# A change to a kernel

A Trainium2 kernel in raw Bass for eight cores. Each change is traced through the code before it is run; then its result is given, and at the end why.

## The inputs

From the reference program:

~~~python
kernel_name = 'mk_sandwich_d1_jaxref_2048_765626'
def setup_inputs(seed: int = 0):
    np.random.seed(seed)
    _w = jnp.asarray
    def _L0_attn_setup():
        import jax, jax.numpy as jnp
        import numpy as np
        D_MODEL = 2048
        N_HEADS = 16
        HEAD_DIM = D_MODEL // N_HEADS
        B, T = (2, 2048)
        key = jax.random.key(seed)
        ks = jax.random.split(key, 9)
        s = 0.02
        x = jax.random.normal(ks[0], (B, T, D_MODEL), dtype=jnp.float32)
        Wq = jax.random.normal(ks[1], (N_HEADS, D_MODEL, HEAD_DIM), dtype=jnp.float32) * s
        bq = jax.random.normal(ks[2], (N_HEADS, HEAD_DIM), dtype=jnp.float32) * s
        Wk = jax.random.normal(ks[3], (N_HEADS, D_MODEL, HEAD_DIM), dtype=jnp.float32) * s
        bk = jax.random.normal(ks[4], (N_HEADS, HEAD_DIM), dtype=jnp.float32) * s
        Wv = jax.random.normal(ks[5], (N_HEADS, D_MODEL, HEAD_DIM), dtype=jnp.float32) * s
        bv = jax.random.normal(ks[6], (N_HEADS, HEAD_DIM), dtype=jnp.float32) * s
        Wo = jax.random.normal(ks[7], (D_MODEL, D_MODEL), dtype=jnp.float32) * s
        bo = jax.random.normal(ks[8], (D_MODEL,), dtype=jnp.float32) * s
        return {'x': x, 'Wq': Wq, 'bq': bq, 'Wk': Wk, 'bk': bk, 'Wv': Wv, 'bv': bv, 'Wo': Wo, 'bo': bo}
    _L0_attn_in = _L0_attn_setup()
    def _L0_ffn_setup():
        import jax, jax.numpy as jnp
        import numpy as np
        EPS = 1e-07
        def per_token_quant_int8(x, eps=EPS):
            absmax = jnp.max(jnp.abs(x), axis=-1, keepdims=True)
            scale = jnp.maximum(absmax, eps) / 127.0
            q = jnp.clip(jnp.round(x / scale), -128, 127).astype(jnp.int8)
            return (q, scale)
        key = jax.random.key(seed)
        k1, k2, k3, k4 = jax.random.split(key, 4)
        B, S, IN, OUT = (4, 4096, 2048, 2048)
        x = jax.random.normal(k1, (B, S, IN), dtype=jnp.float32)
        weight = jax.random.randint(k2, (OUT, IN), -127, 128, dtype=jnp.int32).astype(jnp.int8)
        w_scale = jax.random.uniform(k3, (OUT, 1), dtype=jnp.float32) * 0.01 + 0.0001
        bias = jax.random.normal(k4, (OUT,), dtype=jnp.float32)
        return {'x': x, 'weight': weight, 'w_scale': w_scale, 'bias': bias}
    _L0_ffn_in = _L0_ffn_setup()
    _d = {
        "L0_attn_x": _L0_attn_in["x"],
        "L0_attn_Wq": _L0_attn_in["Wq"],
        "L0_attn_bq": _L0_attn_in["bq"],
        "L0_attn_Wk": _L0_attn_in["Wk"],
        "L0_attn_bk": _L0_attn_in["bk"],
        "L0_attn_Wv": _L0_attn_in["Wv"],
        "L0_attn_bv": _L0_attn_in["bv"],
        "L0_attn_Wo": _L0_attn_in["Wo"],
        "L0_attn_bo": _L0_attn_in["bo"],
        "L0_ffn_weight": _L0_ffn_in["weight"],
        "L0_ffn_w_scale": _L0_ffn_in["w_scale"],
        "L0_ffn_bias": _L0_ffn_in["bias"],
    }
    _x0 = _d["L0_attn_x"]
    _d["L0_attn_x"] = jax.random.normal(jax.random.fold_in(jax.random.key(seed), 1), (4, 4096, 2048), dtype=_x0.dtype)
    del _x0
    return _d
~~~

## The kernel

This version passes the check below. Parts that the changes do not touch are left out, as marked.

~~~python
import contextlib
import numpy as np
import ml_dtypes
import concourse.bass as bass
import concourse.mybir as mybir
from concourse.bass_utils import run_bass_kernel_spmd
F32 = mybir.dt.float32
BF16 = mybir.dt.bfloat16
I8 = mybir.dt.int8
ALU = mybir.AluOpType
AF = mybir.ActivationFunctionType
AX = mybir.AxisListType
LN_EPS = 1e-5
Q_EPS = 1e-7
ROUND = 12582912.0
T, C, H, D = 4096, 2048, 16, 128
NT = T // 128
KC = C // 128
NG = 4
SCALE = float(D) ** -0.5
LAG = 3
END = 10
RP = 16
SB = 10
V2_AT = 17
class Plan:
    def __init__(self, tiles, chunks, queries, jobs, rounds, copies, o_from, splits, combs):
        self.tiles, self.chunks, self.queries, self.jobs = tiles, chunks, queries, jobs
        self.rounds, self.copies = rounds, copies
        self.NK, self.NC = len(tiles), len(queries)
# ... lines 31 to 44 left out
        self.groups = [1 if ks[1][1] else 4 for ks in self.keys]
# ... lines 46 to 119 left out
    def bound_due(self, g):
        for h in (g // self.N + 1, g // self.N):
            i = g - (h - 1) * self.N
            if 1 <= h < H and i in self.bound_at:
                return h, self.bound_at[i]
        return None
    def comb_due(self, g):
        if g >= H * self.N:
            return (H - 1, self.NC - 1) if g == H * self.N + LAG + 3 else None
        for h in (g // self.N, g // self.N - 1):
            i = g - h * self.N
            if 0 <= h < H and i in self.comb_at:
                return h, self.comb_at.index(i)
        return None
    def split_due(self, g):
        for h in (g // self.N, g // self.N - 1):
            i = g - h * self.N
            if 0 <= h < H and i in self.split_at:
                return h, self.split_at.index(i)
        return None
    def sums_due(self, g):
        for late in (2, 0):
            u = g - LAG - late
            if 0 <= u < H * self.N and self.ends[u % self.N] and \
                    self.late[self.steps[u % self.N][0]] == late:
                return u
        return None
    def copy_due(self, g):
        for h in (g // self.N, g // self.N - 1):
            i = g - h * self.N
            if self.copies and 0 <= h < H and i in self.copies:
                return h, self.copies.index(i)
        return None
    def bounded_before(self, h, j):
        kind = self.jobs[j][0]
        before = [(g, i) for g in (h - 1, h) for i in self.bounds
                  if g >= 0 and self.bounds[i][0] == kind and (g, i) < (h, j)]
        return max(before) if before else None
    def xt(self, t, kc):
        a, n = next((a, n) for a, n in self.chunks if a <= t < a + n)
        return a * 128 * KC + kc * n * 128 + (t - a) * 128
    def frees(self, lo, hi):
        of = [j for j, (kind, c) in enumerate(self.jobs)
              for a, n in [(self.queries if kind == "q" else self.chunks)[c]]
              for x, m in self.chunks if x <= a < x + m
              if x * 128 * KC < hi and (x + m) * 128 * KC > lo]
        return max(of) if of else None
EVEN = [(0, 3), (3, 3), (6, 3), (9, 4), (13, 4), (17, 4)]
PLANS = [
    Plan(list(range(21)), EVEN, EVEN,
         [("q", 0), ("k", 5), ("k", 4), ("k", 3), ("q", 5), ("q", 4), ("q", 3),
          ("k", 0), ("k", 1), ("k", 2), ("q", 1), ("q", 2)],
         [[5, 4, 3], [0, 1, 2]], [6, 14, 21, 34, 51, 72], 30,
         [10, 15, 21, 34, 51, 72], [14, 19, 25, 38, 55, 78]),
    Plan(list(range(20, 32)) + list(range(20)),
         [(4 * c, 4) for c in range(8)],
         [(1, 3), (4, 4), (8, 4)],
         [("q", 0), ("k", 7), ("k", 6), ("k", 5), ("k", 4), ("k", 3),
          ("k", 0), ("k", 1), ("k", 2), ("q", 1), ("q", 2)],
         [[7, 6, 5, 4], [3, 0, 1, 2]], None, 46,
         [27, 55, 87], [30, 58, 90]),
]
NKM = max(p.NK for p in PLANS)
NQM = max(p.NQ for p in PLANS)
NCM = max(p.NC for p in PLANS)
KQ = max(p.NK + p.NQ for p in PLANS) * 128
SEMS = (["id_in", "const_in", "cst", "wqk0", "wqk1"]
        + ["wv%d%d" % (s, k) for s in range(2) for k in range(4)] + ["bv%d" % g for g in range(NG)]
        + ["x_in%d" % i for i in range(4)] + ["ws%d" % i for i in range(4)] + ["wc"]
        + ["bn_a", "sd_a", "rs_a", "nm_a", "ln_a", "tp_mm", "tp_ev"]
        + ["job_mm", "job_ev"] + ["vs%d" % i for i in range(4)] + ["vl0", "vl1"]
        + ["sq_ok", "misc_mm", "misc_rd", "kr_ok", "km_ok", "bt_ok", "pw_ok", "negb_ok"]
        + ["s_mm", "exp_ok", "mask_ok", "pv_mm", "den_mm", "hi_ok", "lo_ok", "rec_ok", "yc_ok", "y_ev"]
        + ["ys%d" % i for i in range(4)]
        + ["wo%d" % i for i in range(4)] + ["w8%d" % i for i in range(4)]
        + ["cw_in", "cf_in", "bo_in", "bo_a", "bo_ok", "yj0", "yj1", "xc0", "xc1", "xc2", "xc3"]
        + ["o_mm", "bn_o", "bn_c", "bn_l", "ag_a", "ag_c", "sd_c", "rs_c", "nm_c",
           "ln2", "x1_ok", "ln3", "am_ok", "sc_ok", "rc_ok", "qt_ok", "qn_ok", "qx0", "qx1",
           "f_mm", "f_ev", "fb_ok", "ln4", "res_ok", "tl_f", "tl_b", "ln5", "tl_ok",
           "out0", "out1", "out2", "out3", "out_l"])
class Seen:
    def __init__(self, eng, sems):
        self.eng, self.sems, self.top = eng, sems, {}
    def wait_ge(self, name, value):
        if value > self.top.get(name, 0):
            self.top[name] = value
            self.eng.wait_ge(self.sems[name], value)
def build_nc():
    nc = bass.Bass("TRN2", target_bir_lowering=False,
                   detect_race_conditions=False,
                   dynamic_dma_scratch_size=8192)
    def dram(name, shape, dtype, kind=None):
        return (nc.dram_tensor(name, shape, dtype, kind=kind) if kind else
                nc.dram_tensor(name, shape, dtype)).ap()
# ... lines 214 to 225 left out
    place = dram("place", [1, 1], mybir.dt.int32, "ExternalInput")
    out_t = dram("out", [NQM * 128, C], F32, "ExternalOutput")
    v_g = dram("v_g", [NG, T, 512], BF16)
    yt_h = dram("yt_h", [NQM, 128, H, 128], BF16)
    with contextlib.ExitStack() as top:
        S = {k: top.enter_context(nc.semaphore(k)) for k in SEMS}
        base = 8448
        area = base + 2 * KC * T
        KB = 1024
        def at(name, shape, dtype, off):
            return nc.alloc_sbuf_tensor_at(name, shape, dtype, offset=off)
        xT = at("xT", [128, KC * T], BF16, base)
        small = area
        tri = at("tri", [128, 128], BF16, small + 256)
        ident = at("ident", [128, 128], BF16, small)
        sel1 = at("sel1", [128, 128], BF16, small + 512)
        ones = at("ones", [128, 128], BF16, small + 768)
        sel2 = at("sel2", [128, 128], BF16, small + 1024)
        sel4 = at("sel4", [128, 128], BF16, small + 1280)
        bqk = at("bqk", [128, 2 * H], F32, small + 1536)
        bn6 = at("bn6", [128, 4, 6], F32, small + 1664)
        mv = at("mv", [128, 2], F32, small + 1760)
        c_sd = at("c_sd", [128, 1], F32, small + 1824)
        c_rs = at("c_rs", [128, 4], F32, small + 1856)
        c_nm = at("c_nm", [128, 4], F32, small + 1888)
        kr = at("kr", [128, 2], F32, small + 1920)
        kq4 = at("kq4", [128, 4], F32, small + 1952)
        km1 = at("km1", [128, 1], F32, small + 1984)
        km = at("km", [128, 2], F32, small + 2016)
        qm = at("qm", [128, NCM], F32, small + 2048)
        bt = at("bt", [128, 1], F32, small + 2080)
        pw = at("pw", [128, 1], F32, small + 2112)
        half = at("half", [128, 1], F32, small + 2144)
        negb = at("negb", [128, 2 * NCM], F32, small + 2496)
# ... lines 260 to 266 left out
        A = area + 3 * KB
        wv = [at("wv%d" % s, [128, KC, 512], BF16, A + 16 * KB * s) for s in range(2)]
        xin = [at("xin%d" % i, [128, C], F32, A + o * KB) for i, o in enumerate((32, 40, 48, 76))]
        stage = at("stage", [128, 4, 4 * 512], F32, base + 24 * KC * 128 * 2)
        mva = at("mva", [128, 2, 2], F32, small + 2880)
        warm = at("warm", [128, 1], F32, small + 2912)
        xln = at("xln", [128, 2, C], BF16, A + 56 * KB)
        vst = at("vst", [128, 4, 512], BF16, A + 64 * KB)
        bvb = at("bvb", [128, C], F32, A + 68 * KB)
        wqk = [at("wqk0", [128, 2, KC, 128], BF16, A + 76 * KB),
               at("wqk1", [128, 2, KC, 128], BF16, A + 68 * KB)]
        v_sb = [at("v_sb%d" % p, [128, NKM, 128], BF16, A + 8 * KB * p) for p in range(2)]
        kq = [at("kq0", [128, KQ], BF16, A + 32 * KB), at("kq1", [128, KQ], BF16, A + 16 * KB)]
        yT = at("yT", [128, 4, 512], BF16, A + 27 * KB)
        sqk = at("sqk", [128, 4, 512], BF16, A + 43 * KB)
        sqq = at("sqq", [128, 512], BF16, A + 47 * KB)
        hi = at("hi", [128, 512], BF16, A + 48 * KB)
        lo = at("lo", [128, 512], BF16, A + 49 * KB)
        P = at("P", [128, RP, 512], BF16, A + 50 * KB)
        rb = at("rb", [128, 512], F32, A + 66 * KB)
        even = PLANS[0].NK * 256
        ysb = [at("ysb%d" % p, [128, 512], F32, A + 8 * KB * p + even) for p in range(2)]
        x1 = [at("x1_0", [128, C], F32, A), at("x1_1", [128, C], F32, A + 56 * KB),
              at("x1_2", [128, C], F32, A + 24 * KB), at("x1_3", [128, C], F32, A + 8 * KB)]
        wrk = at("wrk", [128, C], F32, A + 16 * KB)
        yj = at("yj", [128, 2, H, 128], BF16, A + 32 * KB)
        bohl = at("bohl", [128, C], BF16, A + 40 * KB)
        qn = at("qn", [128, C], BF16, A + 44 * KB)
        fo = at("fo", [128, C], F32, A + 48 * KB)
        qx0 = at("qx0", [128, KC, 128], BF16, A + 64 * KB)
        late = base + 14 * KC * 512
        qx1 = [at("qx1_%d" % i, [128, KC, 128], BF16, late + 4 * KB * i) for i in range(2)]
        fo1 = at("fo1", [128, C], F32, late + 8 * KB)
# ... lines 300 to 305 left out
        with nc.psum_tensor("tp", [128, 4, 1024], BF16) as tp:
            pass
        ps = top.enter_context(nc.psum_tensor("ps", [128, 8, 512], F32))
        S_BANK, Y_BANK, DEN, MISC, JOB = 0, 2, 4, 5, 6
        def xt_cols(pl, t0, n, kc):
            o = pl.xt(t0, kc)
            return xT[:, o:o + n * 128]
        def xt_half(pl, t, u):
            n = (pl.xt(t, 1) - pl.xt(t, 0)) // 128
            o = pl.xt(t, 8 * u)
            first = next(a for a, m in pl.chunks if a <= t < a + m)
            o -= (t - first) * 128
            return xT[:, o:o + 8 * n * 128].rearrange("p (k n) -> p k n", n=n * 128)[
                :, :, (t - first) * 128:(t - first) * 128 + 128]
        def k_cols(pl, h, a, n):
            return kq[h % 2][:, a * 128:(a + n) * 128]
        def q_cols(pl, h, a, n):
            o = (pl.NK + a - pl.q0) * 128
            return kq[h % 2][:, o:o + n * 128]
        def wo_cols(n, kc):
            o = (7 - n) * KC * 512 + kc * 512
            return xT[:, o:o + 512]
        def w8_cols(n, kc):
            o = (3 - n) * KC * 512 + kc * 512
            return xT[:, o:o + 512]
        def qx(pl, j):
            return qx1[j - pl.NQ + 2] if j >= pl.NQ - 2 else qx0
        def ffn(pl, j):
            return fo1 if j == pl.NQ - 2 else fo
        def tile_order(pl):
            order = []
            for j in range(2, pl.NQ):
                order += [("o", j), ("f", j - 2)]
            return order + [("f", pl.NQ - 2), ("f", pl.NQ - 1)]
        def sync_program(sp, pl):
            w = Seen(sp, S)
            NK, NQ, NC, N = pl.NK, pl.NQ, pl.NC, pl.N
            def load_y(j):
                c = next(c for c, (a, m) in enumerate(pl.queries) if j < a - pl.q0 + m)
                if j >= 2:
                    w.wait_ge("o_mm", 4 * (j - 1))
                else:
                    w.wait_ge("s_mm", (H - 1) * N)
                for i in range(4):
                    w.wait_ge("ys%d" % i, 16 * len(range(i, (H - 1) * NC + c + 1, 4)))
                sp.dma_start(out=yj[:, j % 2, :, :], in_=yt_h[j, :, :, :]
                             ).then_inc(S["yj%d" % (j % 2)], 16)
            def load_xc(j):
                if j >= 4:
                    w.wait_ge("out%d" % (j % 4), 16 * (j // 4))
                if j == 0:
                    w.wait_ge("y_ev", H * NC - 1)
                t = pl.q0 + j
                sp.dma_start(out=x1[j % 4][:, :], in_=x_seq[t * 128:(t + 1) * 128, :]
                             ).then_inc(S["xc%d" % (j % 4)], 16)
            def transpose(j):
                w.wait_ge("qn_ok", j + 1)
                if j >= NQ - 2:
                    w.wait_ge("o_mm", 4 * NQ)
                elif j >= 1:
                    w.wait_ge("f_mm", 4 * j)
                else:
                    w.wait_ge("y_ev", H * NC)
                sp.dma_start_transpose(out=qx(pl, j)[:, :, :], in_=qn[:, :]
                                       ).then_inc(S["qx%d" % (j % 2)], 16)
            def load_x(t):
                if t >= 4:
                    w.wait_ge("ln_a", t - 3)
                sp.dma_start(out=xin[t % 4][:, :], in_=x_seq[t * 128:(t + 1) * 128, :]
                             ).then_inc(S["x_in%d" % (t % 4)], 16)
            def load_wv(grp, k):
                if grp == 1:
                    w.wait_ge("wc", k + 1)
                sp.dma_start(out=stage[:, k, :], in_=wv_p[grp, :, k * 2048:(k + 1) * 2048]
                             ).then_inc(S["ws%d" % k], 16)
            def store_v(g, t):
                n = pl.v_no[(g, t)]
                w.wait_ge("job_ev", pl.job_no[("v", g, t)] + 1)
                sp.dma_start(out=v_g[g, t * 128:(t + 1) * 128, :], in_=vst[:, n % 4, :]
                             ).then_inc(S["vs%d" % (n % 4)], 16)
            def load_bv(g):
                sp.dma_start(out=bvb[:, g * 512:(g + 1) * 512], in_=bv_b[:, g * 512:(g + 1) * 512]
                             ).then_inc(S["bv%d" % g], 16)
            load_x(0)
            sp.dma_start(out=ident[:, :], in_=masks_in[:, 0:128]).then_inc(S["id_in"], 16)
            load_wv(0, 0)
            load_wv(0, 1)
# ... lines 393 to 398 left out
            load_x(4)
            sp.dma_start(out=tri[:, :], in_=masks_in[:, 128:256]).then_inc(S["const_in"], 16)
            sp.dma_start(out=bqk[:, :], in_=bqk_cols).then_inc(S["const_in"], 16)
            for t in range(NK):
                if t + 5 < NK:
# ... lines 404 to 470 left out
        def load_v(sp, w, pl, h):
            g, p = h // 4, h % 2
            last = max(pl.v_no[(g, t)] for t in range(pl.NK))
            for i in range(4):
                w.wait_ge("vs%d" % i, 16 * len(range(i, last + 1, 4)))
            if h < 2:
                w.wait_ge("job_mm", pl.v_end[2])
            else:
                w.wait_ge("pv_mm", (h - 1) * pl.N)
            sp.dma_start(out=v_sb[p][:, 0:pl.NK, :],
                         in_=v_g[g, 0:pl.NK * 128, (h % 4) * 128:(h % 4) * 128 + 128]
                         .rearrange("(t p) d -> p t d", p=128)).then_inc(S["vl%d" % p], 16)
        def store_out(sp, w, j):
            w.wait_ge("res_ok", j + 1)
            sp.dma_start(out=out_t[j * 128:(j + 1) * 128, :], in_=x1[j % 4][:, :]
                         ).then_inc(S["out%d" % (j % 4)], 16)
        def gpsimd_program(g, pl):
            w = Seen(g, S)
            NC, N = pl.NC, pl.N
            def load_wv(grp, k):
                s = grp % 2
                g.dma_start(out=wv[s][:, 4 * k:4 * k + 4, :],
                            in_=wv_p[grp, :, k * 2048:(k + 1) * 2048]
                            ).then_inc(S["wv%d%d" % (s, k)], 16)
            def load_wqk(h):
                p = 0 if h == 0 else (h - 1) % 2
                if h == 1:
                    w.wait_ge("job_mm", pl.kq_end[0])
                if h == 2:
                    w.wait_ge("job_ev", pl.v_end[3])
                    for i in range(4):
                        w.wait_ge("vs%d" % i, 16 * len(range(i, NG * pl.NK, 4)))
                if h >= 3:
                    w.wait_ge("job_mm", pl.kq_end[h - 2])
                g.dma_start(out=wqk[p][:, 0, :, :], in_=wq_p[h, :, :]).then_inc(S["wqk%d" % p], 16)
                g.dma_start(out=wqk[p][:, 1, :, :], in_=wk_p[h, :, :]).then_inc(S["wqk%d" % p], 16)
# ... lines 507 to 533 left out
            for grp in range(2, NG):
                w.wait_ge("job_mm", pl.v_end[grp - 2])
                for k in range(4):
                    load_wv(grp, k)
            w.wait_ge("cst", 1)
            for c in bound_order:
                bound(0, c)
# ... lines 541 to 584 left out
        def tensor_program(pe, pl):
            w = Seen(pe, S)
            NK, NQ, NJ, NC, N = pl.NK, pl.NQ, pl.NJ, pl.NC, pl.N
            def transposes(t):
                w.wait_ge("ln_a", t + 1)
                for u in (2 * t, 2 * t + 1):
                    if u >= 4:
                        w.wait_ge("tp_ev", u - 3)
                    for k in range(8):
                        kc = (u % 2) * 8 + k
                        mm = pe.transpose(tp[:, u % 4, k * 128:(k + 1) * 128],
                                          xln[:, t % 2, kc * 128:(kc + 1) * 128], ident[:, :])
                    mm.then_inc(S["tp_mm"], 1)
            def open_job(job):
                if job >= 2:
                    w.wait_ge("job_ev", job - 1)
                return JOB + job % 2
            def v_job(grp, t):
                b = open_job(pl.job_no[("v", grp, t)])
                w.wait_ge("tp_ev", 2 * t + 2)
                for kc in range(KC):
                    if grp < 2:
                        w.wait_ge("wc", 4 * grp + kc // 4 + 1)
                    else:
                        w.wait_ge("wv%d%d" % (grp % 2, kc // 4), 16)
                    mm = pe.matmul(ps[:, b, :], xt_cols(pl, t, 1, kc), wv[grp % 2][:, kc, :],
                                   start=(kc == 0), stop=(kc == KC - 1))
                mm.then_inc(S["job_mm"], 1)
# ... lines 613 to 626 left out
            def open_misc(*use):
                if pl.misc[use] >= 1:
                    w.wait_ge("misc_rd", pl.misc[use])
            def bound_sums(h, j):
# ... lines 631 to 633 left out
                if kind == "q":
                    m = 128 * pl.queries[i][1]
                    mm = pe.matmul(ps[:, MISC, 0:m], ones[:, :], sqq[:, 0:m],
                                   start=True, stop=True)
                else:
                    ks = pl.rounds[i]
                    m = 128 * pl.chunks[ks[0]][1]
                    for q in range(4):
                        mm = pe.matmul(ps[32 * q:32 * q + 32, MISC, 0:m], ones[:, 0:32],
                                       sqk[:, min(q, len(ks) - 1), 0:m], start=True, stop=True)
                mm.then_inc(S["misc_mm"], 1)
            def scores(s):
                h, i = s // N, s % N
                c, v, kt, q0, _ = pl.steps[i]
                a, n = pl.queries[c]
                if v == 0:
                    j = max(pl.job_of[("q", c)], pl.last_k)
                    w.wait_ge("job_ev", pl.job_no[("kq", h, j)] + 1)
                if s >= 2:
                    w.wait_ge("exp_ok", s - 1)
                pe.matmul(ps[:, S_BANK + s % 2, q0 * 128:n * 128], k_cols(pl, h, kt, 1),
                          q_cols(pl, h, a + q0, n - q0), start=True, stop=True
                          ).then_inc(S["s_mm"], 1)
            def values(s):
                h, i = s // N, s % N
                c, v, kt, q0, masked = pl.steps[i]
                m = 128 * pl.queries[c][1]
                n = h * NC + c
                if masked:
# ... lines 663 to 665 left out
                if v == 0:
                    w.wait_ge("vl%d" % (h % 2), 16 * (h // 2 + 1))
                    if n >= 2:
                        w.wait_ge("yc_ok" if pl.copies else "y_ev", n - 1)
                pe.matmul(ps[:, Y_BANK + n % 2, q0 * 128:m], v_sb[h % 2][:, kt, :],
                          P[:, s % RP, q0 * 128:m], start=(v == 0),
                          stop=(v == len(pl.keys[c]) - 1)).then_inc(S["pv_mm"], 1)
            def sums(s):
                h, i = s // N, s % N
                c, v = pl.steps[i][:2]
                m = 128 * pl.queries[c][1]
                n, gr = h * NC + c, pl.groups[c]
                if pl.begin[i] == 0 and n >= 1:
                    w.wait_ge("lo_ok", n)
                for u in range(pl.begin[i], v + 1):
                    q0, q = pl.keys[c][u][1], u % gr
                    mm = pe.matmul(ps[32 * q:32 * q + 32, DEN, q0 * 128:m], ones[:, 0:32],
                                   P[:, (s - v + u) % RP, q0 * 128:m],
                                   start=(u < gr), stop=(u >= len(pl.keys[c]) - gr))
                mm.then_inc(S["den_mm"], 1)
            def combine(h, c):
                sel = sel1 if pl.groups[c] == 1 else sel4
                m = 128 * pl.queries[c][1]
                w.wait_ge("lo_ok", h * NC + c + 1)
                open_misc("comb", h, c)
                pe.matmul(ps[:, MISC, 0:m], sel[:, :], hi[:, 0:m], start=True, stop=False)
                pe.matmul(ps[:, MISC, 0:m], sel[:, :], lo[:, 0:m], start=False, stop=True
                          ).then_inc(S["misc_mm"], 1)
            def o_matmul(m):
                jj, k = m // 17, m % 17
                j, n = jj // 4, jj % 4
                job = pl.kq_end[H - 1] + jj
                if k == 0:
                    open_job(job)
                    if n == 0:
                        w.wait_ge("yj%d" % j, 16)
                    w.wait_ge("bo_ok", 1)
                    w.wait_ge("wo%d" % n, 64)
                    pe.matmul(ps[:, JOB + job % 2, :], sel2[:, :],
                              bohl[:, n * 512:(n + 1) * 512], start=True, stop=False)
                    return
                mm = pe.matmul(ps[:, JOB + job % 2, :], yj[:, j, k - 1, :], wo_cols(n, k - 1),
                               start=False, stop=(k == H))
                if k == H:
                    mm.then_inc(S["o_mm"], 1)
            w.wait_ge("id_in", 16)
            transposes(0)
            for t in range(NK):
# ... lines 714 to 718 left out
            for t in range(V2_AT):
                v_job(1, t)
            w.wait_ge("cst", 1)
            for j in range(NJ):
                for kc in range(KC):
# ... lines 724 to 731 left out
            for s in range(H * N + END):
# ... lines 733 to 747 left out
                if 0 <= u < H * N:
                    values(u)
                if pl.sums_due(s) is not None:
                    sums(pl.sums_due(s))
            for kind, j in tile_order(pl):
# ... lines 753 to 767 left out
                else:
                    w.wait_ge("qx%d" % (j % 2), 16 * (j // 2 + 1))
                    if j == 0:
                        w.wait_ge("lo_ok", H * NC)
                        w.wait_ge("misc_rd", len(pl.misc))
                        w.wait_ge("job_ev", pl.kq_end[H - 1] + 8)
# ... lines 774 to 784 left out
        def scalar_program(a, pl):
            w = Seen(a, S)
            NK, NQ, NC, N = pl.NK, pl.NQ, pl.NC, pl.N
            def deviation_a(t):
                w.wait_ge("ag_a", t + 1)
                if t >= 1:
                    w.wait_ge("rs_a", t)
                a.activation(c_sd[:, :], mva[:, t % 2, 1:2], AF.Sqrt, bias=eps[:, :]
                             ).then_inc(S["sd_a"], 1)
            def normalize(t):
                w.wait_ge("nm_a", t + 1)
                if t >= 2:
                    w.wait_ge("tp_mm", 2 * (t - 1))
                w.wait_ge("x_in%d" % (t % 4), 16 * (t // 4 + 1))
                a.activation(xln[:, t % 2, :], xin[t % 4][:, :], AF.Identity,
                             bias=c_nm[:, t % 4:t % 4 + 1], scale=c_rs[:, t % 4:t % 4 + 1]
                             ).then_inc(S["ln_a"], 1)
            w.wait_ge("cst", 1)
            a.activation(warm[:, :], eps[:, :], AF.Sqrt)
            deviation_a(0)
# ... lines 805 to 819 left out
            def copy_values(h, c):
                n, m = h * NC + c, 128 * pl.queries[c][1]
                w.wait_ge("pv_mm", h * N + pl.first[c + 1])
                if n >= 2:
                    w.wait_ge("y_ev", n - 1)
                a.activation(ysb[n % 2][:, 0:m], ps[:, Y_BANK + n % 2, 0:m], AF.Copy
                             ).then_inc(S["yc_ok"], 1)
# ... lines 827 to 845 left out
            def deviation(i):
                w.wait_ge("ag_c", i + 1)
                if i >= 1:
                    w.wait_ge("rs_c", i)
                a.activation(c_sd[:, :], mv[:, 1:2], AF.Sqrt, bias=eps[:, :]).then_inc(S["sd_c"], 1)
            def quantize(j):
                w.wait_ge("rc_ok", j + 1)
                a.activation(wrk[:, :], wrk[:, :], AF.Identity, bias=rnd[:, :],
                             scale=d_rc[:, j % 2:j % 2 + 1]).then_inc(S["qt_ok"], 1)
            def last_norm(j, i):
                deviation(i)
                w.wait_ge("nm_c", i + 1)
                w.wait_ge("fb_ok", 4 * j + 4)
                a.activation(ffn(pl, j)[:, :], ffn(pl, j)[:, :], AF.Identity,
                             bias=c_nm[:, i % 4:i % 4 + 1],
                             scale=c_rs[:, i % 4:i % 4 + 1]).then_inc(S["ln4"], 1)
# ... lines 862 to 885 left out
                    last_norm(j - 2, i)
                    i += 1
            last_norm(NQ - 2, i)
            i += 1
            deviation(i)
            w.wait_ge("nm_c", i + 1)
            for n in range(4):
                w.wait_ge("tl_b", n + 1)
                a.activation(wrk[:, n * 512:(n + 1) * 512], wrk[:, n * 512:(n + 1) * 512],
                             AF.Identity, bias=c_nm[:, i % 4:i % 4 + 1],
                             scale=c_rs[:, i % 4:i % 4 + 1]).then_inc(S["ln5"], 1)
        def vector_program(v, pl):
            w = Seen(v, S)
            NK, NQ, NJ, NC, N = pl.NK, pl.NQ, pl.NJ, pl.NC, pl.N
            v.memset(ones[:, :], 1.0)
            v.memset(sel1[:, :], 0.0)
            v.memset(sel2[:, :], 0.0)
            v.memset(sel4[:, :], 0.0)
            v.memset(half[:, :], 0.5)
            v.memset(rnd[:, :], ROUND)
            v.memset(eps[:, :], LN_EPS)
            v.memset(c127[:, :], 127.0).then_inc(S["bo_a"], 1)
            w.wait_ge("bo_a", 1)
            v.reciprocal(r127[:, :], c127[:, :]).then_inc(S["bo_a"], 1)
            w.wait_ge("bo_a", 2)
            for q in range(4):
                if q < 1:
                    v.memset(sel1[32 * q:32 * q + 1, :], 1.0)
                if q < 2:
                    v.memset(sel2[32 * q:32 * q + 1, :], 1.0)
                last = v.memset(sel4[32 * q:32 * q + 1, :], 1.0)
            last.then_inc(S["cst"], 1)
            stats = {"c": 0}
            def norm_moments(parts, i, tag):
                if i >= 1:
                    w.wait_ge("sd_" + tag, i)
                v.bn_aggr(mv[:, :], parts[:, :, :]).then_inc(S["ag_" + tag], 1)
            def norm_scalars(i, tag):
                w.wait_ge("sd_" + tag, i + 1)
                b = i % 4
                v.reciprocal(c_rs[:, b:b + 1], c_sd[:, :]).then_inc(S["rs_" + tag], 1)
                w.wait_ge("rs_" + tag, i + 1)
                v.tensor_scalar(c_nm[:, b:b + 1], mv[:, 0:1], c_rs[:, b:b + 1], -1.0,
                                ALU.mult, ALU.mult).then_inc(S["nm_" + tag], 1)
            def norm_end(parts, i, tag):
                norm_moments(parts, i, tag)
                norm_scalars(i, tag)
            def norm_stats(src, i, tag, waits=None):
                for k in range(4):
                    if waits:
                        w.wait_ge(waits[0], waits[1] + k)
                    v.bn_stats(bn6[:, k, :], src[:, k * 512:(k + 1) * 512]
                               ).then_inc(S["bn_" + tag], 1)
                stats[tag] += 4
                w.wait_ge("bn_" + tag, stats[tag])
                norm_moments(bn6, i, tag)
            def norm_of(src, i, tag, waits=None):
                norm_stats(src, i, tag, waits)
                norm_scalars(i, tag)
            def x_begin(t):
                w.wait_ge("x_in%d" % (t % 4), 16 * (t // 4 + 1))
                if t >= 1:
                    w.wait_ge("ag_a", t)
                if t >= 2:
                    w.wait_ge("nm_a", t - 1)
                    w.wait_ge("sd_a", t - 1)
                for k in range(4):
                    v.bn_stats(bn6[:, k, :], xin[t % 4][:, k * 512:(k + 1) * 512]
                               ).then_inc(S["bn_a"], 1)
                w.wait_ge("bn_a", 4 * t + 4)
                v.bn_aggr(mva[:, t % 2, :], bn6[:, :, :]).then_inc(S["ag_a"], 1)
            def x_end(t):
                b = t % 4
                w.wait_ge("sd_a", t + 1)
                if t >= 4:
                    w.wait_ge("ln_a", t - 3)
                v.reciprocal(c_rs[:, b:b + 1], c_sd[:, :]).then_inc(S["rs_a"], 1)
                w.wait_ge("rs_a", t + 1)
                v.tensor_scalar(c_nm[:, b:b + 1], mva[:, t % 2, 0:1], c_rs[:, b:b + 1], -1.0,
                                ALU.mult, ALU.mult).then_inc(S["nm_a"], 1)
            def v_out(grp, t):
                n, job = pl.v_no[(grp, t)], pl.job_no[("v", grp, t)]
                w.wait_ge("job_mm", job + 1)
                w.wait_ge("bv%d" % grp, 16)
                if n >= 4:
                    w.wait_ge("vs%d" % (n % 4), 16 * (n // 4))
                v.tensor_tensor(vst[:, n % 4, :], ps[:, JOB + job % 2, :],
                                bvb[:, grp * 512:(grp + 1) * 512], ALU.add
                                ).then_inc(S["job_ev"], 1)
            def kq_out(h, j):
                kind, c = pl.jobs[j]
                a, n = (pl.queries if kind == "q" else pl.chunks)[c]
                job, b = pl.job_no[("kq", h, j)], h if kind == "q" else H + h
                w.wait_ge("job_mm", job + 1)
# ... lines 980 to 983 left out
                else:
                    dst, src = k_cols(pl, h, a, n), sqk[:, pl.round_at[c][1], 0:n * 128]
                v.tensor_scalar(dst, ps[:, JOB + job % 2, 0:n * 128], bqk[:, b:b + 1], None,
                                ALU.add).then_inc(S["job_ev"], 1)
                w.wait_ge("job_ev", job + 1)
                if pl.bounded_before(h, j):
                    w.wait_ge("misc_mm", pl.misc[("bound",) + pl.bounded_before(h, j)] + 1)
                v.tensor_tensor(src, dst, dst, ALU.mult).then_inc(S["sq_ok"], 1)
            def bound_max(h, j):
                kind, i = pl.bounds[j]
                use = pl.misc[("bound", h, j)]
                w.wait_ge("misc_mm", use + 1)
                if kind == "q":
                    m = 128 * pl.queries[i][1]
                    n = h * NC + pl.bound_order.index(i)
                    if n >= NC:
                        w.wait_ge("bt_ok", n - NC + 1)
                    v.tensor_reduce(qm[:, i:i + 1], ps[:, MISC, 0:m], AX.X, ALU.max
                                    ).then_inc(S["misc_rd"], 1)
                    return
                m = 128 * pl.chunks[pl.rounds[i][0]][1]
                v.tensor_reduce(kr[:, i:i + 1], ps[:, MISC, 0:m], AX.X, ALU.max
                                ).then_inc(S["misc_rd"], 1)
                if i == 0:
# ... lines 1008 to 1011 left out
                for q in range(4):
                    last = v.tensor_copy(kq4[0:32, q:q + 1], km1[32 * q:32 * q + 32, :])
                last.then_inc(S["kr_ok"], 1)
                w.wait_ge("kr_ok", 3 * h + 2)
                v.tensor_reduce(kq4[32:64, 0:1], kq4[0:32, :], AX.X, ALU.max
# ... lines 1017 to 1021 left out
                    v.tensor_copy(km[32 * q:32 * q + 32, h % 2:h % 2 + 1], kq4[32:64, 0:1]
                                  ).then_inc(S["km_ok"], 1)
            def mask(s):
                h, i = s // N, s % N
                _, _, _, q0, masked = pl.steps[i]
                if not masked:
                    return
                w.wait_ge("exp_ok", s + 1)
                blk = P[:, s % RP, q0 * 128:q0 * 128 + 128]
                v.tensor_tensor(blk, blk, tri[:, :], ALU.mult).then_inc(S["mask_ok"], 1)
            def split_sums(h, c):
                n, r, m = h * NC + c, 32 * pl.groups[c], 128 * pl.queries[c][1]
                w.wait_ge("den_mm", h * pl.NB + pl.batch[pl.first[c + 1] - 1] + 1)
                if n >= 1:
                    w.wait_ge("misc_mm", pl.misc[("comb", (n - 1) // NC, (n - 1) % NC)] + 1)
                v.tensor_copy(hi[0:r, 0:m], ps[0:r, DEN, 0:m]).then_inc(S["hi_ok"], 1)
                w.wait_ge("hi_ok", n + 1)
                v.tensor_tensor(lo[0:r, 0:m], ps[0:r, DEN, 0:m], hi[0:r, 0:m], ALU.subtract
                                ).then_inc(S["lo_ok"], 1)
            def invert(h, c, part):
                n, m = h * NC + c, 128 * pl.queries[c][1]
                use = pl.misc[("comb", h, c)]
                if part == 0:
                    w.wait_ge("misc_mm", use + 1)
                    if n >= 1:
                        w.wait_ge("y_ev", n)
                    v.reciprocal(rb[:, 0:m // 2], ps[:, MISC, 0:m // 2]).then_inc(S["rec_ok"], 1)
                    return
                v.reciprocal(rb[:, m // 2:m], ps[:, MISC, m // 2:m]).then_inc(S["misc_rd"], 1)
                w.wait_ge("rec_ok", n + 1)
                w.wait_ge("misc_rd", use + 1)
                if n >= 4:
                    w.wait_ge("ys%d" % (n % 4), 16 * (n // 4))
                if pl.copies:
                    w.wait_ge("yc_ok", n + 1)
                    v.tensor_tensor(yT[:, n % 4, 0:m], ysb[n % 2][:, 0:m], rb[:, 0:m], ALU.mult
                                    ).then_inc(S["y_ev"], 1)
                    return
                w.wait_ge("pv_mm", h * N + pl.first[c + 1])
                v.tensor_tensor(yT[:, n % 4, 0:m], ps[:, Y_BANK + n % 2, 0:m], rb[:, 0:m], ALU.mult
                                ).then_inc(S["y_ev"], 1)
            def o_out(jj):
                j, n = jj // 4, jj % 4
                job = pl.kq_end[H - 1] + jj
                src = ps[:, JOB + job % 2, :]
                w.wait_ge("o_mm", jj + 1)
                w.wait_ge("bo_ok", 1)
                v.bn_stats(bn_o[j][:, n, :], src).then_inc(S["bn_o"], 1)
                v.tensor_copy(ob[j][:, n * 512:(n + 1) * 512], src).then_inc(S["job_ev"], 1)
            for t in range(3):
                x_begin(t)
                x_end(t)
            for t in range(NK):
                v_out(0, t)
                if t == 0:
                    x_begin(3)
                if t + 3 < NK:
                    x_end(t + 3)
                if t + 4 < NK:
                    x_begin(t + 4)
                if t >= V2_AT:
                    v_out(1, t)
            w.wait_ge("const_in", 32)
            w.wait_ge("ln_a", NK)
            w.wait_ge("tp_mm", 2 * NK)
            v.memset(hi[:, :], 0.0)
            v.memset(lo[:, :], 0.0)
            for t in range(V2_AT):
                v_out(1, t)
            for j in range(NJ):
                if j - 2 in pl.bounds:
                    bound_max(0, j - 2)
                kq_out(0, j)
            for grp in range(2, NG):
                for t in range(NK):
                    v_out(grp, t)
                    if grp == 2 and t < 2 and NJ - 2 + t in pl.bounds:
                        bound_max(0, NJ - 2 + t)
            for i in range(4):
                w.wait_ge("vs%d" % i, 16 * len(range(i, NG * NK, 4)))
            for s in range(H * N + 1):
                if s >= 1:
# ... lines 1104 to 1120 left out
            def quant_scale(j):
                w.wait_ge("ln3", j + 1)
                v.tensor_reduce(d_am[:, :], wrk[:, :], AX.X, ALU.max, apply_absolute_value=True
                                ).then_inc(S["am_ok"], 1)
                w.wait_ge("am_ok", j + 1)
                v.tensor_scalar(insc[:, j:j + 1], d_am[:, :], Q_EPS, r127[:, :], ALU.max,
                                ALU.mult).then_inc(S["sc_ok"], 1)
                w.wait_ge("sc_ok", j + 1)
                v.reciprocal(d_rc[:, j % 2:j % 2 + 1], insc[:, j:j + 1]).then_inc(S["rc_ok"], 1)
            def quant_out(j):
                w.wait_ge("qt_ok", j + 1)
                if j >= 1:
                    w.wait_ge("qx%d" % ((j - 1) % 2), 16 * ((j - 1) // 2 + 1))
                else:
                    w.wait_ge("bo_ok", 1)
                v.tensor_scalar(qn[:, :], wrk[:, :], ROUND, None, ALU.subtract
                                ).then_inc(S["qn_ok"], 1)
            def f_out(j, n):
                w.wait_ge("f_mm", 4 * j + n + 1)
                if n == 0:
                    w.wait_ge("cw_in", 16)
                    if 1 <= j < NQ - 2:
                        w.wait_ge("res_ok", j)
                v.scalar_tensor_tensor(ffn(pl, j)[:, n * 512:(n + 1) * 512], ps[:, 4 + n, :],
                                       insc[:, j:j + 1], wsc[:, n * 512:(n + 1) * 512],
                                       ALU.mult, ALU.mult).then_inc(S["f_ev"], 1)
            def first_residual(j):
                w.wait_ge("ln2", j + 1)
                w.wait_ge("xc%d" % (j % 4), 16 * (j // 4 + 1))
                v.tensor_tensor(x1[j % 4][:, :], wrk[:, :], x1[j % 4][:, :], ALU.add
                                ).then_inc(S["x1_ok"], 1)
            def second_norm(j, i):
                w.wait_ge("x1_ok", j + 1)
                w.wait_ge("nm_c", i)
                norm_of(x1[j % 4][:, :], i, "c")
            def last_norm(j, i):
                w.wait_ge("nm_c", i)
                norm_of(ffn(pl, j)[:, :], i, "c", ("fb_ok", 4 * j + 1))
            def last_residual(j):
                w.wait_ge("ln4", j + 1)
                v.tensor_tensor(x1[j % 4][:, :], ffn(pl, j)[:, :], x1[j % 4][:, :], ALU.add
                                ).then_inc(S["res_ok"], 1)
            def tail_part(n):
                part = wrk[:, n * 512:(n + 1) * 512]
                w.wait_ge("f_mm", 4 * NQ - 3 + n)
                v.scalar_tensor_tensor(part, ps[:, n, :], insc[:, NQ - 1:NQ],
                                       wsc[:, n * 512:(n + 1) * 512], ALU.mult, ALU.mult
                                       ).then_inc(S["tl_f"], 1)
                w.wait_ge("cf_in", 16)
                w.wait_ge("tl_f", n + 1)
                v.tensor_tensor(part, part, fb[:, n * 512:(n + 1) * 512], ALU.add
                                ).then_inc(S["tl_b"], 1)
                w.wait_ge("tl_b", n + 1)
                v.bn_stats(bn_o[0][:, n, :], part).then_inc(S["bn_l"], 1)
# ... lines 1175 to 1233 left out
        def sync(sp):
            even = sp.value_load(place) == 0
            with sp.If(even):
                sync_program(sp, PLANS[0])
            with sp.Else():
                sync_program(sp, PLANS[1])
        def gpsimd(g):
            even = g.value_load(place) == 0
            with g.If(even):
                gpsimd_program(g, PLANS[0])
            with g.Else():
                gpsimd_program(g, PLANS[1])
        def tensor(pe):
            even = pe.value_load(place) == 0
            with pe.If(even):
                tensor_program(pe, PLANS[0])
            with pe.Else():
                tensor_program(pe, PLANS[1])
        def scalar(a):
            even = a.value_load(place) == 0
            with a.If(even):
                scalar_program(a, PLANS[0])
            with a.Else():
                scalar_program(a, PLANS[1])
        def vector(v):
            even = v.value_load(place) == 0
            with v.If(even):
                vector_program(v, PLANS[0])
            with v.Else():
                vector_program(v, PLANS[1])
# ... lines 1264 to 1270 left out
def make_in_maps(x, Wq, bq, Wk, bk, Wv, bv, Wo, bo, w8, w_scale, fbias):
    bf = ml_dtypes.bfloat16
    B = x.shape[0]
    def per_head(w):
        return np.ascontiguousarray(
            w.reshape(H, KC, 128, D).transpose(0, 2, 1, 3).reshape(H, 128, C))
    def per_group(w):
        return np.ascontiguousarray(
            w.reshape(KC, 128, 4, 512).transpose(2, 1, 0, 3).reshape(4, 128, KC * 512))
# ... lines 1280 to 1291 left out
    for core in range(2 * B):
# ... lines 1293 to 1303 left out
def assemble_out(results, B):
    out = np.empty((B, T, C), np.float32)
    for core in range(2 * B):
        b, h = divmod(core, 2)
        pl = PLANS[h]
        o = np.asarray(results[core]["out"])
        for j in range(pl.NQ):
            t = pl.tiles[pl.q0 + j]
            out[b, t * 128:(t + 1) * 128, :] = o[j * 128:(j + 1) * 128, :]
    return out
_NC_CACHE = {}
def kernel(L0_attn_x, L0_attn_Wq, L0_attn_bq, L0_attn_Wk, L0_attn_bk,
# ... lines 1316 to 1318 left out
    B = x.shape[0]
# ... lines 1320 to 1332 left out
~~~

## The check

Each version is built for the chip and then run in the instruction-level simulator with its race detector on. The run must end, and the outputs must be finite and agree with the reference within bounds. A version can fail by a data race, a semaphore race, a deadlock, NaN or inf, wrong values, a read of memory that it has not written, or a refusal by the build. The simulator fills memory that was never written with NaN and refuses most reads of bytes that still belong to an earlier tile.

## Change 1, to the kernel above

~~~diff
--- before.py
+++ after.py
@@ -183,7 +183,7 @@
 NQM = max(p.NQ for p in PLANS)
 NCM = max(p.NC for p in PLANS)
 KQ = max(p.NK + p.NQ for p in PLANS) * 128
-SEMS = (["id_in", "const_in", "cst", "wqk0", "wqk1"]
+SEMS = (["id_in", "const_in", "cst", "rw_ok", "wqk0", "wqk1"]
         + ["wv%d%d" % (s, k) for s in range(2) for k in range(4)] + ["bv%d" % g for g in range(NG)]
         + ["x_in%d" % i for i in range(4)] + ["ws%d" % i for i in range(4)] + ["wc"]
         + ["bn_a", "sd_a", "rs_a", "nm_a", "ln_a", "tp_mm", "tp_ev"]
@@ -238,10 +238,10 @@
         small = area
         tri = at("tri", [128, 128], BF16, small + 256)
         ident = at("ident", [128, 128], BF16, small)
-        sel1 = at("sel1", [128, 128], BF16, small + 512)
+        row1 = at("row1", [128, 1], F32, small + 512)
+        row01 = at("row01", [128, 1], F32, small + 544)
         ones = at("ones", [128, 128], BF16, small + 768)
         sel2 = at("sel2", [128, 128], BF16, small + 1024)
-        sel4 = at("sel4", [128, 128], BF16, small + 1280)
         bqk = at("bqk", [128, 2 * H], F32, small + 1536)
         bn6 = at("bn6", [128, 4, 6], F32, small + 1664)
         mv = at("mv", [128, 2], F32, small + 1760)
@@ -281,7 +281,7 @@
         sqk = at("sqk", [128, 4, 512], BF16, A + 43 * KB)
         sqq = at("sqq", [128, 512], BF16, A + 47 * KB)
         hi = at("hi", [128, 512], BF16, A + 48 * KB)
-        lo = at("lo", [128, 512], BF16, A + 49 * KB)
+        hilo = at("hilo", [128, 512], BF16, A + 49 * KB)
         P = at("P", [128, RP, 512], BF16, A + 50 * KB)
         rb = at("rb", [128, 512], F32, A + 66 * KB)
         even = PLANS[0].NK * 256
@@ -684,12 +684,10 @@
                                    start=(u < gr), stop=(u >= len(pl.keys[c]) - gr))
                 mm.then_inc(S["den_mm"], 1)
             def combine(h, c):
-                sel = sel1 if pl.groups[c] == 1 else sel4
-                m = 128 * pl.queries[c][1]
+                r, m = 32 * pl.groups[c], 128 * pl.queries[c][1]
                 w.wait_ge("lo_ok", h * NC + c + 1)
                 open_misc("comb", h, c)
-                pe.matmul(ps[:, MISC, 0:m], sel[:, :], hi[:, 0:m], start=True, stop=False)
-                pe.matmul(ps[:, MISC, 0:m], sel[:, :], lo[:, 0:m], start=False, stop=True
+                pe.matmul(ps[:, MISC, 0:m], ones[0:r, :], hilo[0:r, 0:m], start=True, stop=True
                           ).then_inc(S["misc_mm"], 1)
             def o_matmul(m):
                 jj, k = m // 17, m % 17
@@ -898,9 +896,9 @@
             w = Seen(v, S)
             NK, NQ, NJ, NC, N = pl.NK, pl.NQ, pl.NJ, pl.NC, pl.N
             v.memset(ones[:, :], 1.0)
-            v.memset(sel1[:, :], 0.0)
+            v.memset(row1[:, :], 0.0)
+            v.memset(row01[:, :], 0.0)
             v.memset(sel2[:, :], 0.0)
-            v.memset(sel4[:, :], 0.0)
             v.memset(half[:, :], 0.5)
             v.memset(rnd[:, :], ROUND)
             v.memset(eps[:, :], LN_EPS)
@@ -908,12 +906,15 @@
             w.wait_ge("bo_a", 1)
             v.reciprocal(r127[:, :], c127[:, :]).then_inc(S["bo_a"], 1)
             w.wait_ge("bo_a", 2)
+            v.memset(sel2[0:1, :], 1.0)
+            v.memset(sel2[32:33, :], 1.0)
             for q in range(4):
-                if q < 1:
-                    v.memset(sel1[32 * q:32 * q + 1, :], 1.0)
-                if q < 2:
-                    v.memset(sel2[32 * q:32 * q + 1, :], 1.0)
-                last = v.memset(sel4[32 * q:32 * q + 1, :], 1.0)
+                v.memset(row01[32 * q:32 * q + 2, :], 1.0)
+                last = v.memset(row1[32 * q:32 * q + 2, :], 1.0)
+            last.then_inc(S["rw_ok"], 1)
+            w.wait_ge("rw_ok", 1)
+            for q in range(4):
+                last = v.memset(row1[32 * q:32 * q + 1, :], 0.0)
             last.then_inc(S["cst"], 1)
             stats = {"c": 0}
             def norm_moments(parts, i, tag):
@@ -1034,10 +1035,12 @@
                 w.wait_ge("den_mm", h * pl.NB + pl.batch[pl.first[c + 1] - 1] + 1)
                 if n >= 1:
                     w.wait_ge("misc_mm", pl.misc[("comb", (n - 1) // NC, (n - 1) % NC)] + 1)
-                v.tensor_copy(hi[0:r, 0:m], ps[0:r, DEN, 0:m]).then_inc(S["hi_ok"], 1)
+                v.tensor_scalar(hi[0:r, 0:m], ps[0:r, DEN, 0:m], row1[0:r, :], None, ALU.mult
+                                ).then_inc(S["hi_ok"], 1)
                 w.wait_ge("hi_ok", n + 1)
-                v.tensor_tensor(lo[0:r, 0:m], ps[0:r, DEN, 0:m], hi[0:r, 0:m], ALU.subtract
-                                ).then_inc(S["lo_ok"], 1)
+                v.scalar_tensor_tensor(hilo[0:r, 0:m], ps[0:r, DEN, 0:m], row01[0:r, :],
+                                       hi[0:r, 0:m], ALU.mult, ALU.subtract
+                                       ).then_inc(S["lo_ok"], 1)
             def invert(h, c, part):
                 n, m = h * NC + c, 128 * pl.queries[c][1]
                 use = pl.misc[("comb", h, c)]
@@ -1085,7 +1088,7 @@
             w.wait_ge("ln_a", NK)
             w.wait_ge("tp_mm", 2 * NK)
             v.memset(hi[:, :], 0.0)
-            v.memset(lo[:, :], 0.0)
+            v.memset(hilo[:, :], 0.0)
             for t in range(V2_AT):
                 v_out(1, t)
             for j in range(NJ):
~~~

### Trace

1. The diff, hunk by hunk.
 - `SEMS` gains `rw_ok`.
 - `sel1` (256 bytes at small+512) becomes `row1` and `row01`, each [128, 1] F32, at small+512 and small+544. `sel4` at small+1280 goes.
 - `lo` at A+49 KB becomes `hilo`, with the same shape and offset.
 - `combine` changes from two full-height matmuls (`sel` with `hi`, `sel` with `lo`) to one, `ones[0:r, :]` with `hilo[0:r, 0:m]`, into bank MISC (5).
 - The vector prologue clears `row1` and `row01` instead of `sel1` and `sel4`. It sets `sel2` rows 0 and 32, sets row pairs, and clears the even row of each pair in `row1` behind a wait on `rw_ok`. `cst` moves to the last of these.
 - `split_sums` uses `tensor_scalar` with `row1`, then `scalar_tensor_tensor` with `row01` and `hi`.
 - The later memset of `lo` becomes one of `hilo`.

2. Semaphore total. The groups of `SEMS` up to `wc` give 26, to `tp_ev` 33, to `vl1` 41, to `negb_ok` 49, to `y_ev` 59, to `w83` 71, to `xc3` 82, to `nm_c` 91, to `qx1` 101, to `tl_ok` 110 and to `out_l` 115. With `rw_ok` that is 116, under the 256 per core. `rw_ok` has one increment, from `last.then_inc(S["rw_ok"], 1)`, and one wait for 1, so no other increment can meet that wait.

3. Addresses. small = 8448 + 2*16*4096 = 139520. `row1` covers 140032 to 140035 and `row01` 140064 to 140067, both multiples of 4. `ones` starts at 140288, so neither new tensor touches it or `ident`, `tri`. The bytes are a subset of the old `sel1`. `hilo` occupies the 1 KB from A+49 KB, between `hi` and `P`, as `lo` did.

4. Contents of the masks. Both are cleared on 128 rows. For q = 0 the pair memsets set rows 0:2 in both; for q = 1, rows 32:34; for q = 3, rows 96:98. The second loop clears `row1` rows 0, 32, 64, 96. Final state: `row1` is 1 on rows 1, 33, 65, 97; `row01` is 1 on rows 0, 1, 32, 33, 64, 65, 96, 97. Every start partition is a multiple of 32.

5. Can the overlapping memsets land in the wrong order? The clearing memsets precede `v.memset(c127[:, :], 127.0).then_inc(S["bo_a"], 1)` on the vector queue, which the Trainium skill's PSUM page calls strict FIFO, and the setting memsets follow waits on `bo_a` 1 and 2. The set-then-clear pair in `row1` is split by `w.wait_ge("rw_ok", 1)`, whose increment sits on the final `row1` memset of q = 3. The earlier memsets of that loop are ahead of it in the same queue. `sel2` keeps its clear before `bo_a` and its two row sets after it, ahead of the `cst` increment.

6. Does a vector read of the masks need its own wait? A same-engine read after a write is not made safe by the drain. The vector program later waits for `sd_a` in `x_end(0)`; the scalar program begins with `w.wait_ge("cst", 1)` and then calls `deviation_a`, which increments `sd_a`. The last mask memset increments `cst`, so it is finished before any `split_sums`. `row01` was written still earlier, ahead of `rw_ok`. Both reads are ordered.

7. What the denominator bank holds. `sums` writes `ps[32 * q:32 * q + 32, DEN, ...]` with `ones[:, 0:32]` as stationary operand, so all 32 rows of a quadrant hold the same sum D_q. For a group count of 1, r = 32; for 4, r = 128. So rows 32q and 32q+1 carry equal values. Since the old selection used row 32q with weight 1, every column of those rows had to be written and finite; the other rows of the quadrant come from the same matmuls over the same columns.

8. Arithmetic by row in `split_sums`. First op: `hi` is bf16(D_q) on row 32q+1 and 0 elsewhere. Second op: (D * `row01`) - `hi`. Row 32q gives bf16(D_q - 0), the high part. Row 32q+1 gives bf16(D_q - bf16(D_q)), the low part. Rows 32q+2 to 32q+31 give 0*D - 0 = 0, and D is finite. This matters because `ones` now weights every row by 1. The sum over r rows is the sum over q of high plus low, the same number as the old pair of matmuls gave.

9. Could the operand order of `scalar_tensor_tensor` flip the subtraction? The arguments are output, in0 = the PSUM block, scalar = `row01`, in1 = `hi`, ops mult then subtract. `f_out` has the same argument places, but mult and mult would hide an order. The first op is applied with the scalar and its result is the left side of the second, matching the written intent and `tensor_tensor` with subtract in the old line. The form reads as in0*scalar - in1; nothing printed supports a reversal.

10. Legality. `tensor_scalar` reads one PSUM tensor with a [r, 1] F32 pointer scalar and writes bf16 into SBUF, as `kq_out` does with `bqk`. `scalar_tensor_tensor` has one PSUM tensor input, one SBUF tensor and one SBUF pointer scalar; the limit of one PSUM tensor input is kept. Both SBUF inputs start at partition 0, so the quadrant hazard does not arise. There is no reduction into bf16.

11. The new matmul. For r = 32: stationary [32, 128], moving [32, m], output 128 partitions by m ≤ 512 columns, one bank. Start partitions are 0, row tile 0. For r = 128 it is full height. start and stop are both true, so the output overwrites. Could a 32-row matmul meet another row tile's write to MISC? The other MISC writers that are printed have contraction 128, and `open_misc("comb", h, c)` waits for the vector engine's read of the previous use, which itself follows `misc_mm`. No two writes to MISC are in flight.

12. Counts. `misc_mm` still rises once per combine, since only the second old matmul incremented it. `hi_ok` and `lo_ok` rise once per split: n = 0 waits for `hi_ok` 1, a middle n = 40 for 41, and the last n = 16*NC-1 for 16*NC. `invert` and the tail's `lo_ok` wait for H*NC see unchanged totals.

13. Reuse of the buffers. For n ≥ 1 the overwrite of `hilo` waits on `misc_mm` of combine n-1, the only PE reader. `hi` is now read only by the vector engine; its next overwrite follows that wait too, and combine n-1 waited for `lo_ok` n, so the previous read is complete. DEN's last reader increments `lo_ok`, and the next batch opens with `w.wait_ge("lo_ok", n)`. The two zero memsets keep their place after `ln_a` and `tp_mm`, so `xin` readers are done. `fo` later covers both buffers; `f_out` waits for `f_mm`, whose matmuls follow all combines on PE.

14. Rows outside r. With r = 32 the old matmul read 128 rows of `hi` and relied on the memset. The new one reads only rows 0:32 of `hilo`, all just written by the second op. A group-4 combine reads 128 rows, all written. No unwritten byte is reached. Lines left out in `bound_sums` and elsewhere could name `sel1`, `sel4` or `lo`; no printed line does after the change.

15. Weighing. Masks, split, sum, counts and reuse all close. The riskiest new access is the vector read of `row1` and `row01` as pointer scalars, closed by the scalar program's `w.wait_ge("cst", 1)` before `sd_a`. The riskiest value is the unit weight on idle rows, closed by the zeros in `row01`. The forecast is a pass.

Verdict before the run: it passes the check (chance of passing: 92 in 100).

### Result

The version passed the check. It also gave the right result on a Trainium2 chip.

## Why change 1 passed

A near version failed with a data race:

~~~text
RaceCondition: Single-core race (core 0)
WRITE(row1_46) without proper synchronization with prior op WRITE(row1_46) which is DVE instruction #13, but this WRITE is only synchronized with DVE instructions through #9.
Prior Instruction I-38408 : DVE Memset out=[dt.float32@row1_46_set:[[1, 2], [1, 1]]] mode=Const constant=1065353216 
Current Instruction I-38409 : DVE Memset out=[dt.float32@row1_46_set:[[1, 1], [1, 1]]] mode=Const constant=0 
~~~

From that version to this one:

~~~diff
--- before.py
+++ after.py
@@ -184,5 +184,5 @@
 NCM = max(p.NC for p in PLANS)
 KQ = max(p.NK + p.NQ for p in PLANS) * 128
-SEMS = (["id_in", "const_in", "cst", "wqk0", "wqk1"]
+SEMS = (["id_in", "const_in", "cst", "rw_ok", "wqk0", "wqk1"]
         + ["wv%d%d" % (s, k) for s in range(2) for k in range(4)] + ["bv%d" % g for g in range(NG)]
         + ["x_in%d" % i for i in range(4)] + ["ws%d" % i for i in range(4)] + ["wc"]
@@ -685,5 +685,6 @@
                 mm.then_inc(S["den_mm"], 1)
             def combine(h, c):
-                r = 32 * pl.groups[c]
+                r, m = 32 * pl.groups[c], 128 * pl.queries[c][1]
+                w.wait_ge("lo_ok", h * NC + c + 1)
                 open_misc("comb", h, c)
                 pe.matmul(ps[:, MISC, 0:m], ones[0:r, :], hilo[0:r, 0:m], start=True, stop=True
@@ -910,5 +911,8 @@
             for q in range(4):
                 v.memset(row01[32 * q:32 * q + 2, :], 1.0)
-                v.memset(row1[32 * q:32 * q + 2, :], 1.0)
+                last = v.memset(row1[32 * q:32 * q + 2, :], 1.0)
+            last.then_inc(S["rw_ok"], 1)
+            w.wait_ge("rw_ok", 1)
+            for q in range(4):
                 last = v.memset(row1[32 * q:32 * q + 1, :], 0.0)
             last.then_inc(S["cst"], 1)
~~~

The easiest place to break is the building of `row1`. Four memsets set the pairs `row1[32 * q:32 * q + 2, :]` to 1, and four more on the same engine clear the first row of each pair. The passing version puts `last.then_inc(S["rw_ok"], 1)` and `w.wait_ge("rw_ok", 1)` between them.

The near version had no such wait, and the message names that pair: a Memset of two rows to 1 (I-38408), then a Memset of one row to 0 (I-38409). Counting vector instructions, eight memsets and the reciprocal make #9, which `w.wait_ge("bo_a", 2)` covers. Two `sel2` rows and one `row01` pair follow, so #13 is the first `row1` pair: "only synchronized with DVE instructions through #9". The rule comes from the message: queue position alone does not order two overlapping vector writes for the checker.

The old `sel` masks were safe because the `bo_a` waits stood between clearing and setting. The near version also lacked `w.wait_ge("lo_ok", h * NC + c + 1)` in `combine`. That would leave the PE read of `hilo` without its direct wait; the message does not report it, and its effect alone was not run.

The values hold because `row01` zeroes the idle rows before `ones` sums them.

The trace in hindsight. Step 5 decided it: it asked about the overlapping memsets and closed them with the `rw_ok` wait, the line the near version lacks.

One closing clause is false. Step 11 says "No two writes to MISC are in flight", but the chunk branch of `bound_sums` issues four matmuls into MISC, on four different quadrants, with no wait between them. `open_misc` separates uses, so `combine` is still safe. The 116 semaphores, the addresses and the mask rows recount correctly.

Step 9 rested on an assumed operand order for `scalar_tensor_tensor`; the correct values in the simulator and on the chip settle it. Step 14 left open whether hidden lines name `sel1`, `sel4` or `lo`; the successful build and run settle that for the executed code.

To carry over. When a constant is built by overlapping memsets on the Vector engine, check that a semaphore wait or an explicit drain separates the write of the larger range from the write of the part inside it. When selection weights become all ones, also check that every idle row is written as zero.
